# A change to a kernel

A Trainium2 kernel in Tile for eight cores. Each change is traced through the code before it is run; then its result is given, and at the end why.

## The inputs

From the reference program:

~~~python
kernel_name = 'mk_decoder_preln_d1_seqx_r4_0e44dd'
~~~

The reference program's inputs, by name, type and shape, before any split over the cores:

~~~text
x: bfloat16 [4, 512, 256]
ctx_768: bfloat16 [4, 512, 192]
L0_attn_Wq: bfloat16 [256, 256]
L0_attn_Wk: bfloat16 [256, 256]
L0_attn_Wv: bfloat16 [256, 256]
L0_attn_Wo: bfloat16 [256, 256]
L0_attn_bo: bfloat16 [256]
L0_xattn_Wq: bfloat16 [256, 256]
L0_xattn_bq: bfloat16 [256]
L0_xattn_Wkv: bfloat16 [192, 512]
L0_xattn_bkv: bfloat16 [512]
L0_xattn_Wo: bfloat16 [256, 256]
L0_xattn_bo: bfloat16 [256]
L0_ffn_gate_weight: bfloat16 [8, 256]
L0_ffn_ln_gamma: bfloat16 [256]
L0_ffn_ln_beta: bfloat16 [256]
L0_ffn_wi: bfloat16 [8, 256, 1024]
L0_ffn_wo: bfloat16 [8, 1024, 256]
L0_ffn_conf_w1: bfloat16 [128, 256]
L0_ffn_conf_b1: bfloat16 [128]
L0_ffn_conf_w2: bfloat16 [1, 128]
L0_ffn_conf_b2: bfloat16 [1]
L0_ffn_comp_w: bfloat16 [1, 256]
L0_ffn_comp_b: bfloat16 [1]
~~~

## The kernel

This version passes the check below. Parts that the changes do not touch are left out, as marked.

~~~python
import numpy as np
import ml_dtypes
import concourse.bass as bass
import concourse.tile as tile
from concourse import mybir
BF = mybir.dt.bfloat16
F32 = mybir.dt.float32
F16 = mybir.dt.float16
I32 = mybir.dt.int32
U32 = mybir.dt.uint32
ALU = mybir.AluOpType
ACTF = mybir.ActivationFunctionType
AX = mybir.AxisListType
NH = 16
EPS = 1e-5
NB = 11
ALLC = [list(range(8))]
def input_shard_spec():
    return {
        "x": (("core_a", "core_b"), None, None),
        "ctx_768": (("core_a", "core_b"), None, None),
    }
def host_tables():
# ... lines 24 to 54 left out
    e8 = np.tile(np.arange(8)[None, :], (128, 1))
    tc0 = np.concatenate(
        [np.eye(128), tri, np.ones((128, 128)), mh, 8.0 - e8, np.tile(np.arange(160)[None, :], (128, 1))], axis=1
# ... lines 58 to 65 left out
def kernel(tc, ins, outs):
# ... lines 67 to 78 left out
    ):
        cache = {}
        def t(name, shape, dt=BF):
            if name not in cache:
                cache[name] = sb.tile(shape, dt, name=name)
            return cache[name]
        def psc(shape=(128, 1024), dt=F32):
            return ps.tile(list(shape), dt, name="sc", tag="sc")
        def pm(shape, dt=F32):
            return ps.tile(shape, dt, name="m", tag="m")
        def po(shape, dt=F32):
            return ps.tile(shape, dt, name="o", tag="o")
# ... lines 91 to 142 left out
        wi = t("wi", [128, 8, 2, 1024])
# ... lines 144 to 159 left out
        V = t("V", [128, 4, NH, 17])
# ... lines 161 to 166 left out
        def swap_weights(i, cp_):
            s4 = wqkv[:, i].rearrange("p k (a two) -> p k a two", two=2)
            d4 = wsw[:, i].rearrange("p k (a two) -> p k a two", two=2)
            cp_(d4[:, :, :, 0], s4[:, :, :, 1])
            cp_(d4[:, :, :, 1], s4[:, :, :, 0])
# ... lines 172 to 192 left out
        KT = t("KT", [128, 2, 512])
# ... lines 194 to 197 left out
        def s1_stats(u):
            st = t(f"st1{u}", [128, 2, 6], F32)
            mv = t(f"mv1{u}", [128, 2, 2], F32)
            for i in range(2):
                nc.vector.bn_stats(out=st[:, i], in_=xs[:, u, i])
            for i in range(2):
                nc.vector.bn_aggr(out=mv[:, i], in_=st[:, i])
            rs = t(f"rs1{u}", [128, 2], F32)
            nc.scalar.activation(rs[:], mv[:, :, 1], ACTF.Ln, bias=epsb[:, 0:1])
            nc.scalar.activation(rs[:], rs[:], ACTF.Exp, scale=-0.5)
            return mv, rs
        def s1_norm(u, mv, rs):
            for i in range(2):
                nc.vector.tensor_scalar(
                    out=xn[:, u, i], in0=xs[:, u, i], scalar1=mv[:, i, 0:1], scalar2=rs[:, i : i + 1], op0=ALU.subtract, op1=ALU.mult
                )
        def s1_transpose(u):
            sp = po([128, 2, 128])
            for k in range(2):
                for i in range(2):
                    nc.tensor.matmul(sp[:, k], lhsT=xn[:, u, i, k * 128 : (k + 1) * 128], rhs=sel[:, i], start=(i == 0), stop=(i == 1))
            nc.scalar.copy(xq[:, u], sp[:])
            for i in range(2):
                pt = pm([128, 2, 128], BF)
                for k in range(2):
                    nc.tensor.transpose(pt[:, k], xn[:, u, i, k * 128 : (k + 1) * 128], ident)
                nc.scalar.copy(xnT[:, :, 2 * u : 2 * u + 2, i, :], pt[:].rearrange("p k (a j) -> p k a j", a=2))
        def s1_qproj(u):
            qp = po([128, 2, 2, 128])
            for ct in range(2):
                for s in range(2):
                    w = wqkv[:, 0] if s == 0 else wsw[:, 0]
                    for k in range(2):
                        nc.tensor.matmul(
                            qp[:, ct, s], lhsT=w[:, k, ct * 128 : (ct + 1) * 128], rhs=xq[:, u, k], start=(k == 0), stop=(k == 1)
                        )
            return qp
        def s1_qrope(u, qp):
            tq = wk.tile([128, 2, 2, 128], BF, name="tq")
            nc.vector.tensor_tensor(
                out=tq[:], in0=qp[:], in1=tabq[:, u, None].to_broadcast([128, 2, 2, 128]), op=ALU.mult
            )
            nc.vector.tensor_tensor(out=qr[:, u], in0=tq[:, :, 0], in1=tq[:, :, 1], op=ALU.add)
        def s1_kproj(u, ct, kp):
            for s in range(2):
                w = wqkv[:, 1] if s == 0 else wsw[:, 1]
                for k in range(2):
                    nc.tensor.matmul(
                        kp[:, s],
                        lhsT=w[:, k, ct * 128 : (ct + 1) * 128],
                        rhs=xnT[:, k, 2 * u : 2 * u + 2],
                        start=(k == 0),
                        stop=(k == 1),
                    )
        def s1_krope(u, ct, kp):
            tk = wk.tile([128, 2, 256], BF, name="tk")
            nc.vector.tensor_tensor(out=tk[:], in0=kp, in1=tabk[:, u], op=ALU.mult)
            nc.vector.tensor_tensor(out=KT[:, ct, 256 * u : 256 * u + 256], in0=tk[:, 0], in1=tk[:, 1], op=ALU.add)
        def s1_v(u):
            vp = pm([128, 2, 256])
            for j in range(2):
                for k in range(2):
                    nc.tensor.matmul(vp[:, j], lhsT=xnT[:, k, 2 * u + j], rhs=wqkv[:, 2, k], start=(k == 0), stop=(k == 1))
            nc.scalar.copy(V[:, 2 * u : 2 * u + 2, :, 0:16], vp[:].rearrange("p j (h d) -> p j h d", d=16))
        def g_kv1():
            ks = [pm([128, 2, 256])]
            s1_kproj(1, 0, ks[0])
            yield
            s1_krope(1, 0, ks[0][:])
            ks.append(pm([128, 2, 256]))
            s1_kproj(1, 1, ks[1])
            yield
            s1_krope(1, 1, ks[1][:])
            s1_v(1)
        Pb = t("Pb", [128, 4, 8, 128])
        pcount = [0]
        last_exp = [None]
        rcs = t("rcs", [128, 2, 2, NH], F32)
        def make_chunks(a, u):
            if a == 0:
                kts = [[0]] if u == 0 else [[0, 1], [2]]
                cs = [[(ct, kt, 0)] for g in kts for ct in range(2) for kt in g]
                cs.append([(0, 2 * u + 1, 64), (1, 2 * u + 1, 64)])
            else:
                cs = [[(ct, kt, 0)] for ct in range(2) for kt in range(4)]
            ph = {"a": a, "u": u, "total": sum(len(c) for c in cs) * 8, "n": 0, "O": None}
            return [(ph, c, i == len(cs) - 1) for i, c in enumerate(cs)]
        def scores(chunk):
            ph, c, _ = chunk
# ... lines 287 to 289 left out
            for ct, kt, q0 in c:
                w = 128 - q0
                K, Q = (KT, QTm) if a == 0 else (K2T, Q2m)
                hw = 512 // w
                for h0 in range(0, 8, hw):
                    hn = min(8, hw)
                    nc.tensor.matmul(
                        sc[:, n : n + hn * w],
# ... lines 298 to 302 left out
                    n += hn * w
            return sc
        def expo(chunk, sc):
            ph, c, _ = chunk
            u = ph["u"]
            if c[0][2] == 0:
                P = Pb[:, pcount[0] % 4]
                pcount[0] += 1
                last_exp[0] = nc.scalar.activation(P.rearrange("p h q -> p (h q)"), sc[:], ACTF.Exp, scale=0.25)
                return [P], (P[:, :, 0:64] if ph["a"] == 0 and c[0][1] == 2 * u else None)
            P = Ph[u]
            v = P[:].rearrange("p c h q -> p (c h) q")[:, :, 64:128]
            nc.scalar.activation(v, sc[:].rearrange("p (c q) -> p c q", q=64), ACTF.Exp, scale=0.25)
            return [P[:, 0], P[:, 1]], v
        def cut(v):
            if v is not None:
                n = v.shape[1]
                nc.vector.tensor_tensor(out=v, in0=v, in1=mdiag[:, None, :].to_broadcast([128, n, 64]), op=ALU.mult)
        def pv(chunk, Ps):
            ph, c, _ = chunk
            if ph["O"] is None:
                ph["O"] = po([128, NH, 17])
            Vt = V if ph["a"] == 0 else V2
            for (ct, kt, q0), P in zip(c, Ps):
                for h in range(8):
# ... lines 328 to 336 left out
        def attention(chunks, sides, sides2, late):
            one, two, pending = [], [], []
            done = StopIteration
            scs = [scores(chunks[0]), scores(chunks[1])]
            for i, c in enumerate(chunks):
                Ps, v = expo(c, scs[i])
                one += [f() for f in sides.get(i, [])]
                two += [f() for f in sides2.get(i, [])]
                one = [g for g in one if next(g, done) is not done]
                two = [g for g in two if next(g, done) is not done]
                if i + 2 < len(chunks):
                    scs.append(scores(chunks[i + 2]))
                cut(v)
                pending.append((c, Ps))
                keep_last = v is not None and not c[2]
                while len(pending) > (1 if keep_last else 0):
                    pv(*pending.pop(0))
                two = [g for g in two if next(g, done) is not done]
                late(i)
            for g in one + two:
                run(g)
        def run(g):
            for _ in g:
                pass
        def attn_slow(a, u, mbt):
            O = po([128, NH, 17])
            Vt = V if a == 0 else V2
            for hd in range(NH):
                ct, h = hd // 8, hd % 8
                sp = pm([128, 512])
                if a == 0:
                    nc.tensor.matmul(sp[:], lhsT=QTm[:, u, ct, h, :], rhs=KT[:, ct, :], start=True, stop=True)
                else:
                    nc.tensor.matmul(sp[:], lhsT=Q2m[:, u, ct, h, :], rhs=K2T[:, ct, :], start=True, stop=True)
                ss = wk.tile([128, 512], F32, name="ss", bufs=1)
                if a == 0:
                    nc.vector.tensor_tensor(out=ss[:], in0=sp[:], in1=mbt[:, u, :], op=ALU.add)
                else:
                    nc.vector.tensor_copy(ss[:], sp[:])
                mx = wk.tile([128, 1], F32, name="mx", bufs=1)
                nc.vector.tensor_reduce(out=mx[:], in_=ss[:], axis=AX.X, op=ALU.max)
                nc.vector.tensor_scalar(out=mx[:], in0=mx[:], scalar1=-0.25, scalar2=None, op0=ALU.mult)
                pp = xnT[:, 0].rearrange("p a b j -> p (a b j)")
                nc.scalar.activation(pp, ss[:], ACTF.Exp, scale=0.25, bias=mx[:])
                tp = pm([128, 4, 128], BF)
                for kt in range(4):
                    nc.tensor.transpose(tp[:, kt], pp[:, kt * 128 : (kt + 1) * 128], ident)
                pT = xnT[:, 1].rearrange("p a b j -> p a (b j)")
                nc.vector.tensor_copy(pT, tp[:])
                for kt in range(4):
                    nc.tensor.matmul(O[:, hd, :], lhsT=pT[:, kt], rhs=Vt[:, kt, hd, :], start=(kt == 0), stop=(kt == 3))
            return O
        def g_norm(a, u, getO, wo_i, res_in, res_out):
            if a == 1:
                nc.gpsimd.tensor_tensor(out=x2b[:, u], in0=x2[:, u], in1=bo2[:], op=ALU.add)
            O = getO()
            rc = rcs[:, a, u]
            nc.vector.reciprocal(rc, O[:, :, 16])
            cxh = wk.tile([128, NH, 16], BF, name="cxh")
# ... lines 396 to 398 left out
            yield
            pt = pm([128, 2, 128], BF)
            cf2 = cxh[:].rearrange("p h d -> p (h d)")
            for k in range(2):
                nc.tensor.transpose(pt[:, k], cf2[:, k * 128 : (k + 1) * 128], ident)
            cT = wk.tile([128, 2, 128], BF, name="cT")
            nc.vector.tensor_copy(cT[:], pt[:])
            yield
            yp = pm([128, 256])
            for k in range(2):
                nc.tensor.matmul(yp[:], lhsT=cT[:, k], rhs=w3[:, wo_i, k], start=(k == 0), stop=(k == 1))
            nc.vector.tensor_tensor(out=res_out, in0=yp[:], in1=res_in, op=ALU.add)
        x2 = t("x2", [128, 2, 256], F32)
        x2b = t("x2b", [128, 2, 256], F32)
        x3 = t("x3", [128, 2, 256], F32)
        xb = t("xb", [128, 2, 256], F32)
        colT = t("colT", [128, 26], F32)
        bo2 = t("bo2", [128, 256], F32)
        def g_q2(u):
# ... lines 418 to 423 left out
            yield
            nc.scalar.activation(rs[:], mv[:, 1:2], ACTF.Ln, bias=epsb[:, 0:1])
            nc.scalar.activation(rs[:], rs[:], ACTF.Exp, scale=-0.5)
            yield
            xn2 = wk.tile([128, 256], BF, name="xn2")
# ... lines 429 to 431 left out
            yield
            pt = pm([128, 2, 128], BF)
            for k in range(2):
                nc.tensor.transpose(pt[:, k], xn2[:, k * 128 : (k + 1) * 128], ident)
            xT = wk.tile([128, 2, 128], BF, name="xT")
            nc.vector.tensor_copy(xT[:], pt[:])
            yield
            qp = pm([128, 2, 128])
            for ct in range(2):
                for k in range(2):
# ... lines 442 to 444 left out
            q2 = wk.tile([128, 2, 128], BF, name="q2")
            for ct in range(2):
                nc.vector.tensor_scalar(
                    out=q2[:, ct], in0=qp[:, ct], scalar1=colT[:, 4 + ct : 5 + ct], scalar2=None, op0=ALU.add
                )
            mask8("g", Q2m[:, u, 1], q2[:, 1])
# ... lines 451 to 453 left out
        def g_norm34(u):
# ... lines 455 to 461 left out
            yield
            nc.scalar.activation(rs[:, 0:1], mv[:, 1:2], ACTF.Ln, scale=1.0 + EPS, bias=epsb[:, 1:2])
            nc.scalar.activation(rs[:, 2:3], mv[:, 1:2], ACTF.Ln, bias=epsb[:, 0:1])
            nc.scalar.activation(rs[:, 1:2], rs[:, 0:1], ACTF.Exp, scale=-0.5)
            nc.scalar.activation(rs[:, 3:4], rs[:, 2:3], ACTF.Exp, scale=-0.5)
            yield
            nc.vector.tensor_scalar(
                out=z[:, u], in0=x3[:, u], scalar1=mv[:, 0:1], scalar2=rs[:, 1:2], op0=ALU.subtract, op1=ALU.mult
            )
            yield
            pt = pm([128, 2, 128], BF)
            for k in range(2):
                nc.tensor.transpose(pt[:, k], z[:, u, k * 128 : (k + 1) * 128], ident)
            zT = wk.tile([128, 2, 128], BF, name="zT")
            nc.vector.tensor_copy(zT[:], pt[:])
            yield
            lp = pm([128, 8])
            for k in range(2):
                nc.tensor.matmul(lp[:], lhsT=zT[:, k], rhs=gwg[:, k], start=(k == 0), stop=(k == 1))
            l = t(f"l{u}", [128, 8], F32)
            nc.vector.tensor_tensor(out=l[:], in0=lp[:], in1=gateb[:], op=ALU.add)
            gating(u, l)
        def g_norm34_dve(u):
# ... lines 485 to 492 left out
            xc = wk.tile([128, 256], BF, name="xc", bufs=1)
            nc.vector.tensor_scalar(out=va[:, 0:1], in0=mv[:, 1:2], scalar1=1.0 + EPS, scalar2=EPS * EPS, op0=ALU.mult, op1=ALU.add)
            nc.vector.tensor_scalar(out=va[:, 1:2], in0=mv[:, 1:2], scalar1=EPS, scalar2=None, op0=ALU.add)
            nc.vector.tensor_scalar(out=xc[:], in0=x3[:, u], scalar1=mv[:, 0:1], scalar2=None, op0=ALU.subtract)
            nc.vector.tensor_scalar(
                out=y[:].bitcast(I32), in0=va[:].bitcast(I32), scalar1=-0.5, scalar2=1597463007.0, op0=ALU.mult, op1=ALU.add
            )
            def step():
                nc.vector.tensor_tensor(out=a[:], in0=va[:], in1=y[:], op=ALU.mult)
                nc.vector.scalar_tensor_tensor(out=a[:], in0=a[:], scalar=-0.5, in1=y[:], op0=ALU.mult, op1=ALU.mult)
                nc.vector.scalar_tensor_tensor(out=y[:], in0=a[:], scalar=1.5, in1=y[:], op0=ALU.add, op1=ALU.mult)
            step()
            yield
            pt = pm([128, 2, 128], BF)
            for k in range(2):
                nc.tensor.transpose(pt[:, k], xc[:, k * 128 : (k + 1) * 128], ident)
            zT = wk.tile([128, 2, 128], BF, name="zT")
            nc.vector.tensor_copy(zT[:], pt[:])
            step()
            step()
            yield
            lp = pm([128, 8])
            for k in range(2):
                nc.tensor.matmul(lp[:], lhsT=zT[:, k], rhs=gwg[:, k], start=(k == 0), stop=(k == 1))
            l = t(f"l{u}", [128, 8], F32)
            nc.vector.scalar_tensor_tensor(out=l[:], in0=lp[:], scalar=y[:, 0:1], in1=gateb[:], op0=ALU.mult, op1=ALU.add)
            gating(u, l)
            nc.vector.tensor_scalar(
                out=z[:, u], in0=x3[:, u], scalar1=mv[:, 0:1], scalar2=y[:, 0:1], op0=ALU.subtract, op1=ALU.mult
            )
        def residual(u):
            mv, r3 = fr[u][0:2]
            xr = wk.tile([128, 256], F32, name="xr", bufs=1)
            nc.vector.tensor_scalar(
                out=xr[:], in0=x3[:, u], scalar1=mv[:, 0:1], scalar2=r3, op0=ALU.subtract, op1=ALU.mult
            )
            nc.gpsimd.tensor_tensor(out=resid[:, u], in0=x3[:, u], in1=xr[:], op=ALU.add)
        gwg = t("gwg", [128, 2, 8])
        gwb = t("gwb", [128, 2, 8])
# ... lines 532 to 536 left out
        def gating(u, lp):
            oh = ohc[:, 8 * u : 8 * u + 8]
            m = t(f"gm{u}", [128, 2], F32)
            nc.vector.tensor_reduce(out=m[:, 0:1], in_=lp[:], axis=AX.X, op=ALU.max)
            v = t(f"gv{u}", [128, 8], F32)
            nc.vector.scalar_tensor_tensor(out=v[:], in0=lp[:], scalar=m[:, 0:1], in1=w8, op0=ALU.is_equal, op1=ALU.mult)
            mv = t(f"gmv{u}", [128, 1], F32)
            nc.vector.tensor_reduce(out=mv[:], in_=v[:], axis=AX.X, op=ALU.max)
            nc.vector.tensor_scalar(out=oh, in0=v[:], scalar1=mv[:, 0:1], scalar2=None, op0=ALU.is_equal)
            lgs[u] = (lp, m)
        lgs = {}
        def weight(u):
            lp, m = lgs[u]
            lg = t(f"lg{u}", [128, 8], F32)
            nc.vector.tensor_scalar(out=lg[:], in0=lp[:], scalar1=m[:, 0:1], scalar2=None, op0=ALU.subtract)
            th = t(f"th{u}", [128, 2, 8], F32)
            nc.scalar.activation(th[:, 0], lg[:], ACTF.Tanh, scale=0.5)
            nc.gpsimd.tensor_scalar(out=th[:, 1], in0=th[:, 0], scalar1=-1.0, scalar2=1.0, op0=ALU.mult, op1=ALU.add)
            nc.vector.reciprocal(th[:, 1], th[:, 1])
            sm = t(f"sm{u}", [128, 1], F32)
            nc.vector.scalar_tensor_tensor(
                out=th[:, 0], in0=th[:, 0], scalar=1.0, in1=th[:, 1], op0=ALU.add, op1=ALU.mult, accum_out=sm[:]
            )
            nc.vector.reciprocal(wgt[:, u : u + 1], sm[:])
        def route(u):
            oh = ohc[:, 8 * u : 8 * u + 8]
            rk = pm([128, 2, 8])
            nc.tensor.matmul(rk[:, 0], lhsT=tri, rhs=oh, start=True, stop=True)
            nc.tensor.matmul(rk[:, 1], lhsT=ones, rhs=oh, start=True, stop=True)
            P = t(f"Pm{u}", [128, 384])
            r = t(f"rt{u}", [128, 4], F32)
            sc8 = t(f"sc8{u}", [128, 8], F32)
            nc.vector.scalar_tensor_tensor(
                out=sc8[:], in0=rk[:, 0], scalar=1.0, in1=oh, op0=ALU.mult, op1=ALU.mult, accum_out=r[:, 0:1]
            )
            nc.vector.scalar_tensor_tensor(
                out=P[:, 0:256].rearrange("p (e j) -> p e j", e=8),
                in0=iota32[:, None, :].to_broadcast([128, 8, 32]),
                scalar=r[:, 0:1],
                in1=oh[:, :, None].to_broadcast([128, 8, 32]),
                op0=ALU.is_equal,
                op1=ALU.mult,
            )
            return [rk, r, P]
        def gather(u, P, s0, s1, XT):
            gp = po([128, 2, s1 - s0])
            for k in range(2):
                nc.tensor.matmul(gp[:, k], lhsT=z[:, u, k * 128 : (k + 1) * 128], rhs=P[:, s0:s1], start=True, stop=True)
            n = s1 - s0
            for a0 in range(0, n, 128):
                a1 = min(n, a0 + 128)
                for k in range(2):
                    nc.vector.tensor_scalar(
                        out=XT[:, k, s0 + a0 : s0 + a1],
                        in0=gp[:, k, a0:a1],
                        scalar1=colT[:, k : k + 1],
                        scalar2=colT[:, 2 + k : 3 + k],
                        op0=ALU.mult,
                        op1=ALU.add,
                    )
        zer = t("zer", [128, 8], F32)
        nc.gpsimd.memset(zer[:], 0.0)
        def g_extras(u, rk, r, P):
            oh = ohc[:, 8 * u : 8 * u + 8]
            xe = t(f"xe{u}", [128, 4, 8], F32)
            nE = xe[:, 3]
            nc.vector.tensor_copy(nE, rk[:, 1])
            nc.vector.tensor_scalar(out=r[:, 2:3], in0=r[:, 0:1], scalar1=31.5, scalar2=-1000.0, op0=ALU.is_lt, op1=ALU.mult)
            nc.vector.tensor_scalar(out=xe[:, 0], in0=nE, scalar1=32.5, scalar2=None, op0=ALU.is_gt)
            yield
            nc.vector.scalar_tensor_tensor(out=xe[:, 0], in0=nE, scalar=64.5, in1=xe[:, 0], op0=ALU.is_gt, op1=ALU.add)
            nc.vector.scalar_tensor_tensor(out=xe[:, 0], in0=nE, scalar=96.5, in1=xe[:, 0], op0=ALU.is_gt, op1=ALU.add)
            nc.vector.tensor_tensor_scan(out=xe[:, 1], data0=xe[:, 0], data1=zer[:], initial=0.0, op0=ALU.add, op1=ALU.add)
            yield
            xid = t(f"xid{u}", [128, 4], F32)
            tmp8 = t(f"tmp8{u}", [128, 3, 8], F32)
            for k in range(3):
                nc.vector.tensor_scalar(
                    out=tmp8[:, k], in0=xe[:, 1], scalar1=float(k) + 0.5, scalar2=None, op0=ALU.is_lt, op1=ALU.add, accum_out=xid[:, k : k + 1]
                )
            xidi = t(f"xidi{u}", [128, 3], I32)
            nc.vector.tensor_tensor(out=xe[:, 2], in0=xe[:, 1], in1=xe[:, 0], op=ALU.subtract)
            nc.vector.tensor_scalar(out=xidi[:], in0=xid[:, 0:3], scalar1=7.0, scalar2=None, op0=ALU.min)
            yield
            sc8 = t(f"sc8{u}", [128, 8], F32)
            nc.vector.scalar_tensor_tensor(
                out=sc8[:], in0=xe[:, 2], scalar=32.0, in1=oh, op0=ALU.mult, op1=ALU.mult, accum_out=r[:, 1:2]
            )
            nc.vector.tensor_scalar(
                out=r[:, 3:4], in0=r[:, 0:1], scalar1=r[:, 1:2], scalar2=r[:, 2:3], op0=ALU.add, op1=ALU.add
            )
            nc.vector.tensor_scalar(out=P[:, 256:384], in0=iotaX, scalar1=r[:, 3:4], scalar2=None, op0=ALU.is_equal)
        def flat(ap, pat):
            return ap.rearrange(pat)
        alias = {
            (0, 0): flat(Q2m[:, 0], "p a h q -> p (a h q)"),
            (0, 1): flat(Q2m[:, 1], "p a h q -> p (a h q)"),
            (0, 2): (flat(xs[:], "p a b d -> p (a b d)"), flat(cx[:], "p a d -> p (a d)")),
            (1, 0): (flat(wkv[:], "p k d -> p (k d)"), flat(wsw[:], "p a k d -> p (a k d)")),
            (1, 1): flat(Ph[0][:], "p c h q -> p (c h q)"),
            (1, 2): flat(Ph[1][:], "p c h q -> p (c h q)"),
        }
        def spare(u, which, k):
            if u == 0:
                w = wix[:, k] if which == 0 else wox[:, k].rearrange("p (h i) d -> p h (i d)", h=2)
                return [w[:, 0], w[:, 1]]
            w = alias[(which, k)]
            return list(w) if isinstance(w, tuple) else [w[:, 0:1024], w[:, 1024:2048]]
        def spare_weights(u):
            xidi = t(f"xidi{u}", [128, 3], I32)
            for k in range(3):
                s = spare(u, 0, k)
                if u == 0:
                    ev = nc.values_load(xidi[0:1, k : k + 1], engines=(mybir.EngineType.SP,), min_val=0, max_val=7)
                    nc.sync.dma_start(out=wix[:, k], in_=wi[:, bass.ds(ev, 1)].rearrange("p o k i -> p (o k) i"))
                else:
                    ev = nc.values_load(xidi[0:1, k : k + 1], engines=(mybir.EngineType.DVE,), min_val=0, max_val=7)
                    for h in range(2):
                        nc.vector.tensor_copy(s[h], wi[:, bass.ds(ev, 1), h].rearrange("p o i -> p (o i)"))
            for k in range(3):
                s = spare(u, 1, k)
                ev = nc.values_load(xidi[0:1, k : k + 1], engines=(mybir.EngineType.Pool,), min_val=0, max_val=7)
                for h in range(2):
                    nc.gpsimd.tensor_copy(s[h], wo[:, bass.ds(ev, 1), 4 * h : 4 * h + 4].rearrange("p o i d -> p (o i d)"))
        def w_up(u, b, k, i):
            if b < 8:
                return wi[:, b, k, i * 128 : (i + 1) * 128]
            return spare(u, 0, b - 8)[k][:, i * 128 : (i + 1) * 128]
        def w_down(u, b, i):
            if b < 8:
                return wo[:, b, i]
            return spare(u, 1, b - 8)[i // 4][:, (i % 4) * 256 : (i % 4 + 1) * 256]
        def combine_matrix(u):
            P = fr[u][4]
            pt = pm([128, 3, 128], BF)
            for g in range(3):
                nc.tensor.transpose(pt[:, g], P[:, g * 128 : (g + 1) * 128], ident)
            PT = t(f"PT{u}", [128, 3, 128])
            nc.vector.tensor_copy(PT[:], pt[:])
        hTs = [t(f"hT{u}", [128, NB, 8, 32]) for u in range(2)]
        XTs = [t(f"XT{u}", [128, 2, 352]) for u in range(2)]
        def blocks_of(g):
            return list(range(4 * g, min(NB, 4 * g + 4)))
        def g_up(u, g, hold):
            hp = psc([128, 4, 8, 32])
            hold[(u, g)] = hp
            for j, b in enumerate(blocks_of(g)):
                for i in range(8):
                    for k in range(2):
                        nc.tensor.matmul(
                            hp[:, j, i],
                            lhsT=w_up(u, b, k, i),
                            rhs=XTs[u][:, k, b * 32 : (b + 1) * 32],
                            start=(k == 0),
                            stop=(k == 1),
                        )
                    yield
        def gelu(u, g, hold):
            nb = len(blocks_of(g))
            nc.scalar.activation(
                hTs[u][:, 4 * g : 4 * g + nb].rearrange("p b i s -> p (b i s)"),
                hold[(u, g)][:, 0:nb].rearrange("p b i s -> p (b i s)"),
                ACTF.Gelu,
            )
        def down(u, g):
            nb = len(blocks_of(g))
            yp = pm([128, 256])
            for i in range(8):
                for j, b in enumerate(blocks_of(g)):
                    nc.tensor.matmul(
                        yp[32 * j : 32 * j + 32, :],
                        lhsT=hTs[u][:, b, i],
                        rhs=w_down(u, b, i),
                        start=(i == 0),
                        stop=(i == 7),
                        tile_position=(0, 32 * j),
                    )
            nc.vector.tensor_copy(Ys[u][0 : 32 * nb, g], yp[0 : 32 * nb])
        Ys = [t(f"Y{u}", [128, 3, 256]) for u in range(2)]
        for u in range(2):
            nc.gpsimd.memset(Ys[u][96:128, 2], 0.0)
        def g_front(u):
            yield from (g_norm34(u) if u == 0 else g_norm34_dve(u))
            yield
            fr[u] += route(u)
            yield
            gather(u, fr[u][4], 0, 256, XTs[u])
        def ohcount():
            rflat = rcs[:].rearrange("p a u h -> p (a u h)")
            lt = t("lt", [128, 64], F32)
            nc.vector.tensor_scalar(out=lt[:], in0=rflat, scalar1=1e25, scalar2=None, op0=ALU.is_lt)
            sf = t("sf", [128, 64], F32)
            cnt = t("cnt", [128, 1], F32)
            nc.vector.scalar_tensor_tensor(
                out=sf[:], in0=rflat, scalar=1e-30, in1=lt[:], op0=ALU.is_gt, op1=ALU.mult, accum_out=cnt[:]
            )
            nc.vector.tensor_copy(ohc[:, 16:17], cnt[:])
# ... lines 734 to 737 left out
        ov = out[:, :, :].rearrange("b (u j two) d -> u j b two d", u=2, two=2)
        def exchange_onehots():
            with tc.collective(replica_groups=ALLC, shared_outs=[ohall[:]], sems=1) as cc:
                (recv,) = cc.sems
                cc.remote_dma_broadcast_einops(ohall[:], ohc[:], remote_sem=recv, repeat="R p f -> S p R f")
                cc.wait_inc(recv, 16, acquire=[ohall[:]])
        def capacity():
            om = t("om", [128, 2, 8, 16])
            os_ = t("os", [128, 2, 16])
            for a in range(2):
                nc.vector.tensor_tensor(
                    out=om[:, a], in0=ohall[:, :, 0:16], in1=cf[:, 8 * a : 8 * a + 8, None].to_broadcast([128, 8, 16]), op=ALU.mult
                )
                with nc.allow_low_precision("sums of at most eight one-hots are exact"):
                    nc.vector.tensor_reduce(out=os_[:, a], in_=om[:, a].rearrange("p r f -> p f r"), axis=AX.X, op=ALU.add)
            rg = pm([128, 2, 8])
            for u in range(2):
                seq = [(tri, ohc[:, 8 * u : 8 * u + 8]), (trip, os_[:, 1, 8 * u : 8 * u + 8])]
                seq += [(ones, os_[:, 0, 0:8]), (ones, os_[:, 0, 8:16])]
                if u == 1:
                    seq += [(ones, ohc[:, 0:8]), (ones, os_[:, 1, 0:8])]
                for i, (l, r) in enumerate(seq):
                    nc.tensor.matmul(rg[:, u], lhsT=l, rhs=r, start=(i == 0), stop=(i == len(seq) - 1))
            for u in range(2):
                kk = wk.tile([128, 8], F32, name="kk")
                nc.vector.tensor_scalar(out=kk[:], in0=rg[:, u], scalar1=511.5, scalar2=None, op0=ALU.is_lt)
                nc.vector.scalar_tensor_tensor(
                    out=kk[:], in0=kk[:], scalar=1.0, in1=ohc[:, 8 * u : 8 * u + 8], op0=ALU.mult, op1=ALU.mult, accum_out=keep[:, u : u + 1]
                )
        def finish(u):
            PT, Y = cache[f"PT{u}"], Ys[u]
            nc.vector.tensor_tensor(out=keep[:, u : u + 1], in0=keep[:, u : u + 1], in1=wgt[:, u : u + 1], op=ALU.mult)
            cp = po([128, 256])
            for g in range(3):
                nc.tensor.matmul(cp[:], lhsT=PT[:, g], rhs=Y[:, g], start=(g == 0), stop=(g == 2))
            nc.vector.scalar_tensor_tensor(
                out=fin[:, u], in0=cp[:], scalar=keep[:, u : u + 1], in1=resid[:, u], op0=ALU.mult, op1=ALU.add
            )
        def output(u):
            with tc.collective(replica_groups=ALLC, shared_outs=[every[u]], sems=1) as cc:
                (recv,) = cc.sems
                cc.remote_dma_broadcast_einops(every[u], fin[:, u], remote_sem=recv, repeat="R p f -> S p R f")
                cc.wait_inc(recv, 16, acquire=[every[u]])
            ev_ = every[u].rearrange("p (b two) d -> p b two d", two=2)
            if u == 0:
                nc.sync.dma_start(out=ov[u], in_=ev_)
            else:
                nc.sync.dma_start(out=ov[u, :, 0:2], in_=ev_[:, 0:2])
                nc.scalar.dma_start(out=ov[u, :, 2:4], in_=ev_[:, 2:4])
        hold = {}
        def moe_tail(between, fill):
            for n in between:
                for _ in range(n):
                    next(fill, None)
            exchange_onehots()
            gelu(0, 0, hold)
            down(0, 0)
            run(fill)
            gelu(0, 1, hold)
            gather(0, fr[0][4], 256, 352, XTs[0])
            down(0, 1)
            ext = g_extras(1, *fr[1][2:5])
            run(g_up(1, 0, hold))
            gelu(1, 0, hold)
            run(ext)
            run(g_up(0, 2, hold))
            gelu(0, 2, hold)
            gather(1, fr[1][4], 256, 352, XTs[1])
            combine_matrix(0)
            capacity()
            weight(0)
            residual(0)
            spare_weights(1)
            run(g_up(1, 1, hold))
            gelu(1, 1, hold)
            down(0, 2)
            finish(0)
            output(0)
            weight(1)
            residual(1)
            down(1, 0)
            run(g_up(1, 2, hold))
            gelu(1, 2, hold)
            combine_matrix(1)
            down(1, 1)
            down(1, 2)
            finish(1)
            output(1)
        def g_ckv():
            ptc = pm([128, 26], BF)
            nc.tensor.transpose(ptc[:], rows[:], ident[0:26, 0:26])
            nc.vector.tensor_copy(colT[:], ptc[:])
            gate_setup()
            yield
            cxT = xs[:].rearrange("p a b (c d) -> p a (b c) d", d=128)
            for kt in range(4):
                if kt == 2:
                    yield
                pt = pm([128, 2, 128], BF)
                for k in range(2):
                    nc.tensor.transpose(pt[:, k], cx[:, kt, k * 128 : (k + 1) * 128], ident)
                nc.scalar.copy(cxT[:, :, kt], pt[:])
            for ct in range(2):
                yield
                kp = pm([128, 512])
                for k in range(2):
                    nc.tensor.matmul(kp[:], lhsT=wkv[:, k, ct * 128 : (ct + 1) * 128], rhs=cxT[:, k], start=(k == 0), stop=(k == 1))
                nc.scalar.activation(K2T[:, ct], kp[:], ACTF.Identity, bias=colT[:, 6 + ct : 7 + ct])
            for kt2 in range(2):
                yield
                vp = pm([128, 2, 256])
                for j in range(2):
                    for k in range(2):
                        nc.tensor.matmul(vp[:, j], lhsT=cxT[:, k, 2 * kt2 + j], rhs=wkv[:, k, 256:512], start=(k == 0), stop=(k == 1))
                nc.scalar.copy(V2[:, 2 * kt2 : 2 * kt2 + 2, :, 0:16], vp[:].rearrange("p j (h d) -> p j h d", d=16))
            yield
            nc.gpsimd.memset(V2[:, :, :, 16:17], 1.0)
            bvb = t("bvb", [128, 2, 128])
            for k in range(2):
                nc.gpsimd.tensor_copy(bvb[:, k], colT[:, 24 + k : 25 + k].to_broadcast([128, 128]))
            bp = pm([128, 256])
            for k in range(2):
                nc.tensor.matmul(bp[:], lhsT=bvb[:, k], rhs=w3[:, 2, k], start=(k == 0), stop=(k == 1))
            nc.vector.tensor_tensor(out=bo2[:], in0=bp[:], in1=bob[:, 1], op=ALU.add)
            gate_bias()
        def gate_setup():
            for k in range(2):
                nc.gpsimd.tensor_scalar(
                    out=gwg[:, k], in0=colT[:, 8 + 8 * k : 16 + 8 * k], scalar1=colT[:, k : k + 1], scalar2=1.0, op0=ALU.mult, op1=ALU.mult
                )
                nc.gpsimd.tensor_copy(gwb[:, k], colT[:, 8 + 8 * k : 16 + 8 * k])
                nc.gpsimd.tensor_copy(bbc[:, k], colT[:, 2 + k : 3 + k].to_broadcast([128, 128]))
        def gate_bias():
            gp = pm([128, 8])
            for k in range(2):
                nc.tensor.matmul(gp[:], lhsT=bbc[:, k], rhs=gwb[:, k], start=(k == 0), stop=(k == 1))
            nc.vector.tensor_copy(gateb[:], gp[:])
        E = mybir.EngineType
        if True:
# ... lines 877 to 898 left out
            mask8("g", QTm[:, 1, 1], qr[:, 1, 1])
            mask8("v", QTm[:, 1, 0], qr[:, 1, 0])
            for u in range(2):
                nc.gpsimd.tensor_tensor(out=xb[:, u], in0=xo[:, u], in1=bob[:, 0], op=ALU.add)
            phases = [make_chunks(a, u) for a in range(2) for u in range(2)]
            OP = [p[0][0] for p in phases]
            def g_chain(u):
                yield from g_norm(0, u, lambda: OP[u]["O"], 0, xb[:, u], x2[:, u])
                yield from g_q2(u)
            def g_chain3(u):
                yield from g_norm(1, u, lambda: OP[2 + u]["O"], 2, x2b[:, u], x3[:, u])
                yield from g_front(u)
                if u == 0:
                    yield from g_extras(0, *fr[0][2:5])
                    spare_weights(0)
            def g_fill():
                yield from g_up(0, 0, hold)
                yield from g_up(0, 1, hold)
            fill = g_fill()
            def late(i):
                if i == 24:
                    for _ in range(12):
                        next(fill)
            attention(
                sum(phases, []),
                {0: [g_kv1], 1: [g_ckv]},
                {3: [lambda: g_chain(0)], 10: [lambda: g_chain(1)], 18: [lambda: g_chain3(0)]},
                late,
            )
            def between():
                with tc.issue_after(last_exp[0].ins):
                    nc.scalar.preload_act_table_set("gelu_and_others")
                gaps = iter([10, 8, 20, 6, 30, 8, 8])
                for n, _ in enumerate(g_chain3(1)):
                    if n == 1:
                        ohcount()
                    yield next(gaps, 8)
            moe_tail(between(), fill)
        tc.no_sync_barrier()
        pc = pm([128, 8])
        nc.tensor.matmul(pc[:], lhsT=ones, rhs=ohall[:, :, 16], start=True, stop=True)
        tot = t("tot", [1, 1], F32)
        nc.vector.tensor_reduce(out=tot[:], in_=pc[0:1, :], axis=AX.X, op=ALU.add)
        flag = t("flag", [1, 1], I32)
        nc.vector.tensor_copy(flag[:], tot[:])
        rv = nc.values_load(flag[0:1, 0:1], min_val=0, max_val=65536)
        with tc.If(rv < 65536):
            mbt = cx[:].rearrange("p a b -> p (a b)").rearrange("p (a b) -> p a b", a=2)
            nc.sync.dma_start(out=mbt, in_=mb_d[bass.ds(hh, 1)].rearrange("o p u w -> (o p) u w"))
            for u in range(2):
                run(g_norm(0, u, lambda: attn_slow(0, u, mbt), 0, xb[:, u], x2[:, u]))
                run(g_q2(u))
            for u in range(2):
                run(g_norm(1, u, lambda: attn_slow(1, u, None), 2, x2b[:, u], x3[:, u]))
                run(g_front(u))
                if u == 0:
                    run(g_extras(0, *fr[0][2:5]))
                    spare_weights(0)
            ohcount()
            def both():
                yield from g_up(0, 0, hold)
                yield from g_up(0, 1, hold)
            moe_tail([0], both())
~~~

## The check

Each version is built for the chip and then run in the instruction-level simulator with its race detector on. The run must end, and the outputs must be finite and agree with the reference within bounds. A version can fail by a data race, a semaphore race, a deadlock, NaN or inf, wrong values, a read of memory that it has not written, or a refusal by the build. The simulator fills memory that was never written with NaN and refuses most reads of bytes that still belong to an earlier tile. Tile gives a tile its slot at its first write; tiles of one tag take their slots in the order in which the code first writes them, while other ready work may be reordered; a deadlock over slots is found when the kernel is built. The race detector takes semaphore waits and drains, with what follows from them, as order. Queue order serves between TensorE's matmuls and transposes, except in the row-tile case below; on another engine it does not order a compute instruction's write after an earlier compute instruction's read, whatever the distance. It also counts as data races, when nothing orders them, two engines on one PSUM bank and 32-partition quadrant, reads included; two matmuls from different row tiles of one tiling mode into one bank and quadrant; and two Pool instructions in which different Q7 cores both read or both write the same 16 partitions, the cores being counted from each operand's start partition. A wait on an engine's compute instruction covers its earlier compute instructions. Most reads of SBUF or PSUM bytes last written under another tensor's name are refused, padding included.

## Change 1, to the kernel above

~~~diff
--- before.py
+++ after.py
@@ -509,7 +509,6 @@
             zT = wk.tile([128, 2, 128], BF, name="zT")
             nc.vector.tensor_copy(zT[:], pt[:])
             step()
-            step()
             yield
             lp = pm([128, 8])
             for k in range(2):
@@ -577,30 +576,22 @@
                 op0=ALU.is_equal,
                 op1=ALU.mult,
             )
+            nc.vector.tensor_copy(t(f"xe{u}", [128, 4, 8], F32)[:, 3], rk[:, 1])
             return [rk, r, P]
         def gather(u, P, s0, s1, XT):
             gp = po([128, 2, s1 - s0])
             for k in range(2):
                 nc.tensor.matmul(gp[:, k], lhsT=z[:, u, k * 128 : (k + 1) * 128], rhs=P[:, s0:s1], start=True, stop=True)
-            n = s1 - s0
-            for a0 in range(0, n, 128):
-                a1 = min(n, a0 + 128)
-                for k in range(2):
-                    nc.vector.tensor_scalar(
-                        out=XT[:, k, s0 + a0 : s0 + a1],
-                        in0=gp[:, k, a0:a1],
-                        scalar1=colT[:, k : k + 1],
-                        scalar2=colT[:, 2 + k : 3 + k],
-                        op0=ALU.mult,
-                        op1=ALU.add,
-                    )
+            nc.vector.tensor_scalar(
+                out=XT[:, 0, s0:s1], in0=gp[:, 0], scalar1=colT[:, 0:1], scalar2=colT[:, 2:3], op0=ALU.mult, op1=ALU.add
+            )
+            nc.scalar.activation(XT[:, 1, s0:s1], gp[:, 1], ACTF.Identity, scale=colT[:, 1:2], bias=colT[:, 3:4])
         zer = t("zer", [128, 8], F32)
         nc.gpsimd.memset(zer[:], 0.0)
         def g_extras(u, rk, r, P):
             oh = ohc[:, 8 * u : 8 * u + 8]
             xe = t(f"xe{u}", [128, 4, 8], F32)
             nE = xe[:, 3]
-            nc.vector.tensor_copy(nE, rk[:, 1])
             nc.vector.tensor_scalar(out=r[:, 2:3], in0=r[:, 0:1], scalar1=31.5, scalar2=-1000.0, op0=ALU.is_lt, op1=ALU.mult)
             nc.vector.tensor_scalar(out=xe[:, 0], in0=nE, scalar1=32.5, scalar2=None, op0=ALU.is_gt)
             yield
@@ -646,13 +637,12 @@
             xidi = t(f"xidi{u}", [128, 3], I32)
             for k in range(3):
                 s = spare(u, 0, k)
+                ev = nc.values_load(xidi[0:1, k : k + 1], engines=(mybir.EngineType.SP,), min_val=0, max_val=7)
                 if u == 0:
-                    ev = nc.values_load(xidi[0:1, k : k + 1], engines=(mybir.EngineType.SP,), min_val=0, max_val=7)
                     nc.sync.dma_start(out=wix[:, k], in_=wi[:, bass.ds(ev, 1)].rearrange("p o k i -> p (o k) i"))
                 else:
-                    ev = nc.values_load(xidi[0:1, k : k + 1], engines=(mybir.EngineType.DVE,), min_val=0, max_val=7)
                     for h in range(2):
-                        nc.vector.tensor_copy(s[h], wi[:, bass.ds(ev, 1), h].rearrange("p o i -> p (o i)"))
+                        nc.sync.dma_start(out=s[h], in_=wi[:, bass.ds(ev, 1), h].rearrange("p o i -> p (o i)"))
             for k in range(3):
                 s = spare(u, 1, k)
                 ev = nc.values_load(xidi[0:1, k : k + 1], engines=(mybir.EngineType.Pool,), min_val=0, max_val=7)
@@ -668,11 +658,11 @@
             return spare(u, 1, b - 8)[i // 4][:, (i % 4) * 256 : (i % 4 + 1) * 256]
         def combine_matrix(u):
             P = fr[u][4]
-            pt = pm([128, 3, 128], BF)
+            pt = po([128, 3, 128], BF)
             for g in range(3):
                 nc.tensor.transpose(pt[:, g], P[:, g * 128 : (g + 1) * 128], ident)
             PT = t(f"PT{u}", [128, 3, 128])
-            nc.vector.tensor_copy(PT[:], pt[:])
+            nc.scalar.copy(PT[:], pt[:])
         hTs = [t(f"hT{u}", [128, NB, 8, 32]) for u in range(2)]
         XTs = [t(f"XT{u}", [128, 2, 352]) for u in range(2)]
         def blocks_of(g):
@@ -690,7 +680,7 @@
                             start=(k == 0),
                             stop=(k == 1),
                         )
-                    yield
+                    yield 54
         def gelu(u, g, hold):
             nb = len(blocks_of(g))
             nc.scalar.activation(
@@ -698,9 +688,9 @@
                 hold[(u, g)][:, 0:nb].rearrange("p b i s -> p (b i s)"),
                 ACTF.Gelu,
             )
-        def down(u, g):
+        def g_down(u, g):
             nb = len(blocks_of(g))
-            yp = pm([128, 256])
+            yp = po([128, 256])
             for i in range(8):
                 for j, b in enumerate(blocks_of(g)):
                     nc.tensor.matmul(
@@ -711,7 +701,11 @@
                         stop=(i == 7),
                         tile_position=(0, 32 * j),
                     )
-            nc.vector.tensor_copy(Ys[u][0 : 32 * nb, g], yp[0 : 32 * nb])
+                yield 130
+            if (u, g) == (1, 2):
+                nc.vector.tensor_copy(Ys[u][0 : 32 * nb, g], yp[0 : 32 * nb])
+            else:
+                nc.scalar.copy(Ys[u][0 : 32 * nb, g], yp[0 : 32 * nb])
         Ys = [t(f"Y{u}", [128, 3, 256]) for u in range(2)]
         for u in range(2):
             nc.gpsimd.memset(Ys[u][96:128, 2], 0.0)
@@ -785,42 +779,51 @@
                 nc.sync.dma_start(out=ov[u, :, 0:2], in_=ev_[:, 0:2])
                 nc.scalar.dma_start(out=ov[u, :, 2:4], in_=ev_[:, 2:4])
         hold = {}
-        def moe_tail(between, fill):
-            for n in between:
-                for _ in range(n):
-                    next(fill, None)
-            exchange_onehots()
+        def g_first():
+            yield from g_up(0, 0, hold)
             gelu(0, 0, hold)
-            down(0, 0)
-            run(fill)
+            yield from g_up(0, 1, hold)
             gelu(0, 1, hold)
+            yield from g_down(0, 0)
+            combine_matrix(0)
+            yield 200
             gather(0, fr[0][4], 256, 352, XTs[0])
-            down(0, 1)
+            yield 100
+            yield from g_down(0, 1)
+        def take(g, ns):
+            while ns > 0:
+                n = next(g, None)
+                if n is None:
+                    return
+                ns -= n
+        def moe_tail(chain, gaps, fill):
+            for i, _ in enumerate(chain):
+                take(fill, gaps[i])
+            weight(0)
+            residual(0)
+            take(fill, 1e9)
             ext = g_extras(1, *fr[1][2:5])
+            run(g_up(0, 2, hold))
+            gelu(0, 2, hold)
             run(g_up(1, 0, hold))
             gelu(1, 0, hold)
             run(ext)
-            run(g_up(0, 2, hold))
-            gelu(0, 2, hold)
+            spare_weights(1)
             gather(1, fr[1][4], 256, 352, XTs[1])
-            combine_matrix(0)
             capacity()
-            weight(0)
-            residual(0)
-            spare_weights(1)
             run(g_up(1, 1, hold))
             gelu(1, 1, hold)
-            down(0, 2)
+            run(g_down(0, 2))
             finish(0)
             output(0)
             weight(1)
             residual(1)
-            down(1, 0)
+            combine_matrix(1)
+            run(g_down(1, 0))
             run(g_up(1, 2, hold))
             gelu(1, 2, hold)
-            combine_matrix(1)
-            down(1, 1)
-            down(1, 2)
+            run(g_down(1, 1))
+            run(g_down(1, 2))
             finish(1)
             output(1)
         def g_ckv():
@@ -911,10 +914,7 @@
                 if u == 0:
                     yield from g_extras(0, *fr[0][2:5])
                     spare_weights(0)
-            def g_fill():
-                yield from g_up(0, 0, hold)
-                yield from g_up(0, 1, hold)
-            fill = g_fill()
+            fill = g_first()
             def late(i):
                 if i == 24:
                     for _ in range(12):
@@ -925,15 +925,16 @@
                 {3: [lambda: g_chain(0)], 10: [lambda: g_chain(1)], 18: [lambda: g_chain3(0)]},
                 late,
             )
-            def between():
-                with tc.issue_after(last_exp[0].ins):
-                    nc.scalar.preload_act_table_set("gelu_and_others")
-                gaps = iter([10, 8, 20, 6, 30, 8, 8])
+            with tc.issue_after(last_exp[0].ins):
+                nc.scalar.preload_act_table_set("gelu_and_others")
+            def second():
                 for n, _ in enumerate(g_chain3(1)):
                     if n == 1:
                         ohcount()
-                    yield next(gaps, 8)
-            moe_tail(between(), fill)
+                    if n == 4:
+                        exchange_onehots()
+                    yield
+            moe_tail(second(), [500, 400, 1800, 700, 1300, 700, 700, 700], fill)
         tc.no_sync_barrier()
         pc = pm([128, 8])
         nc.tensor.matmul(pc[:], lhsT=ones, rhs=ohall[:, :, 16], start=True, stop=True)
@@ -955,7 +956,5 @@
                     run(g_extras(0, *fr[0][2:5]))
                     spare_weights(0)
             ohcount()
-            def both():
-                yield from g_up(0, 0, hold)
-                yield from g_up(0, 1, hold)
-            moe_tail([0], both())
+            exchange_onehots()
+            moe_tail([], [], g_first())
~~~

### Trace

1. The hunks, in order.
   - `g_norm34_dve`: three Newton steps become two, on `y`, `a` and `va`.
   - `route`: gains a DVE copy of `rk[:, 1]` into `xe{u}[:, 3]`; `g_extras` loses that copy.
   - `gather`: one DVE op for k=0 and one ACT Identity for k=1, both reading `gp` (tag "o").
   - `spare_weights(1)`: DVE copies become SP DMAs into the aliased buffers.
   - `combine_matrix`: `pt` moves from tag "m" to "o" and is evacuated by ACT.
   - `g_up`: yields 54.
   - `down` becomes the generator `g_down` on tag "o", evacuated by ACT except for (1, 2).
   - `g_first`, `take`, `moe_tail`: new order of work.
   - Main body: `exchange_onehots` moves to n == 4; the preload leaves the generator.
   - Slow branch: `exchange_onehots()` then `moe_tail([], [], g_first())`.

2. Newton steps. One `step()` runs before the first yield and one after `zT`. A bit-trick start is off by about 3.5e-2; with e → 1.5e², the error goes to about 1.8e-3, then about 5e-6. `l` is built from bf16 `xc` and `zT`, which are far coarser (about 4e-3), so two steps do not decide values.

3. `xe`. Could `xe{u}[:, 3]` be read under another name or before it is written? `t(f"xe{u}", [128, 4, 8], F32)` goes through `cache`, so `route` and `g_extras` get the same tile. `route(u)` precedes `g_extras(u)` on both paths. `rk` keeps its "m" slot for a shorter time than before. The DVE copy from PSUM to F32 is legal.

4. `gather` and the bank. `gp` is [128, 2, 256] fp32 = 2048 bytes, exactly one bank, so the DVE read of `gp[:, 0]` and the ACT read of `gp[:, 1]` share bank and quadrants. The Trainium skill states that two reads on different engines collide there too. The statements carry no explicit order. They are, however, a same-bank pair of two engines within one tensor, and Tile serializes any such pair with a semaphore, reads included. The collision does not arise. The columns are right: 0:256 or 256:352 for each k. ACT takes [128, 1] scale and bias operands, and Identity is already used here on PSUM input.

5. `spare_weights(1)` shapes. For k=0 and 1, `s` is two 1024-element halves of `Q2m`; for k=2 it is `xs` flat (2·2·256 = 1024) and `cx` flat (4·256 = 1024). The source `wi[:, bass.ds(ev, 1), h]` is [128, 1, 1024], flattened to [128, 1024]. Would the DMA cast, which HWDGE cannot do? `xs` and `cx` take part in bf16 matmuls and bf16 transposes, and serve as bf16 `lhsT` in `w_up`; `wi` is BF by default. No cast. Each partition moves a contiguous 2 KiB run, far from any descriptor limit. `xidi` is written in `run(ext)`, which now precedes `spare_weights(1)`. Tile makes `g_up(1, 2)` wait for the DMA, and makes the DMA wait for earlier readers of `Q2m`, `xs` and `cx`.

6. The fill by hand. `late(24)` takes 12 of the 32 steps of `g_up(0, 0)`, leaving 20 + 32 = 52 steps of 54.
   - Gap 500 takes 10, gap 400 takes 8, gap 1800 takes 34: total 52.
   - Gap 700 emits `gelu(0, 1)` and takes 6 steps of `g_down(0, 0)`.
   - Gap 1300 takes the last 2 (260), the copy and `combine_matrix(0)` (460), `gather` (560), then 6 steps of `g_down(0, 1)` (1340).
   - Gap 700 at n = 5 ends the fill.
   Every yield in `g_first` is a number, so `take` never stops early on a bare None.

7. Slots of tag "o". Can an open `yp` block a tile that its own later matmuls must follow? While a `g_down` is open, only the chain interleaves, and its sole "o" tile is the final `gather(1, ...)`. Under the printed gaps the fill has ended by then; even if it were open, there would be two live tiles, and the passing attention already holds one `O` while the chain's `gather` takes another. Inside `g_first`, each "o" tile is closed before the next is written. In `moe_tail`, `g_down`, `finish`, `combine_matrix` and `gather` run one after another. `O` of the last phase is read at the chain's first step, before `yp` exists. No cycle.

8. Gap count and the place of n == 4. Printed yields of `g_chain3(1)`: two in `g_norm`, two in `g_norm34_dve`, then one before `route` and one after, n = 0..5. So n = 4 falls after `gating(1)`, which writes `ohc[:, 8:16]`; `ohcount` at n = 1 wrote column 16. `gaps` has 8 entries for 6 indices. Parts of `g_norm` and `g_norm34_dve` are left out; no hidden yield is assumed.

9. Exchange. `ohc` is complete when sent and nothing printed writes it later. `capacity()` reads `ohall` after `wait_inc(recv, 16, acquire=[ohall[:]])`. Every core issues exchange, `output(0)`, `output(1)` in the same order, so no cross-core cycle appears. In the slow branch `ohcount()` precedes the exchange.

10. `combine_matrix(0)`. It reads `P[:, 256:384]`, written by the last part of `g_extras(0)`. In the fast path `attention` runs its remaining generators out before the fill gets past `g_up(0, 0)`; in the slow branch `run(g_extras(0, ...))` comes first. The bf16 transpose has 128 columns, unit step. ACT reads the finished `pt`.

11. `g_down` internals. `tile_position=(0, 32 * j)` gives column tiles only, one quadrant each, with one start per quadrant at i = 0. Interleaved chain matmuls go to other banks. The copy covers `0 : 32 * nb`; rows 96:128 of group 2 stay zero from the memset. No unwritten PSUM is read.

12. Remaining order. `g_up(0, 2)` needs `XTs[0][:, :, 256:352]`, written in the fill. `g_up(1, 2)` follows `gather(1, ..., 256, 352)` and `spare_weights(1)`. `weight(0)` and `residual(0)` need only `lgs[0]`, `fr[0]` and `x3`. PSUM tag "sc" is rotated one group at a time, each `gelu` following its `g_up`.

13. Weighing. No step leaves a fault. The riskiest new access is the pair of reads of one full bank by DVE and ACT in `gather`, closed because both go through the one tile `gp`, whose same-bank accesses Tile orders. The next risk is n == 4, which the printed yields place after `gating(1)`. The forecast is that the version passes.

Verdict before the run: it passes the check (chance of passing: 83 in 100).

### Result

The version passed the check.

## Why change 1 passed

A near version read memory that it had not written, or went out of bounds:

~~~text
concourse.bass_interp.WorkerFailure: Worker process crashed during simulation: 5 (exit code 1), 7 (exit code 1)
Worker 5 raised RuntimeError: Attempt to read data for sbuf tensor ohc_219 (id: 51) accessed memory that's partially uninitialized
(The other workers' errors are in this exception's `raised`, and on stderr.)
~~~

From that version to this one:

~~~diff
--- before.py
+++ after.py
@@ -932,7 +932,7 @@
                     if n == 1:
                         ohcount()
+                    if n == 4:
+                        exchange_onehots()
                     yield
-                    if n == 3:
-                        exchange_onehots()
             moe_tail(second(), [500, 400, 1800, 700, 1300, 700, 700, 700], fill)
         tc.no_sync_barrier()
~~~

The easiest place to break is the send of `ohc`. The old `moe_tail` called `exchange_onehots()` only after `for n in between` had run the whole of `g_chain3(1)`. The change moves the call inside that chain, so a count of yields now decides whether `ohc[:, 8:16]` exists when it is sent.

The printed yields are two in `g_norm`, two in `g_norm34_dve`, one in `g_front` before `route` and one after it. `gating(1)`, whose `oh` is `ohc[:, 8 * u : 8 * u + 8]`, is traced between index 3 and index 4. `if n == 4: exchange_onehots()` stands before `yield`, so it is reached after that write. Columns 0 to 7 come from `gating(0)` in `attention`, and column 16 from `ohcount()` at `n == 1`.

The near version called it after its own `yield` for `n == 3`. That resumes before the chain is asked for item 4, so the broadcast reads all of `ohc` with columns 8 to 15 unwritten. The message names this tensor: `ohc_219` "partially uninitialized". The rule that decides comes from the check: a version can fail by a read of memory that it has not written. The column is inferred, since the message names only the tensor. In the slow branch `run(g_front(u))` and `ohcount()` both precede the call.

On a chip. No chip run of this version is shown, and a pass in the simulator leaves that open.

The trace in hindsight. The forecast was right. Step 8 decided it, placing `n == 4` after `gating(1)`; step 13 named it only as the second risk, behind the bank shared in `gather`. Step 8 rested on left-out parts of `g_norm` and `g_norm34_dve` holding no yield. The two runs settle that: a hidden yield there would have put `gating(1)` after the exchange in this version too. The recounted fill agrees: 10 + 8 + 34 = 52 steps, then 6 of `g_down(0, 0)`. The pass also settles, for the simulator, the two-engine read of `gp` and the "o" slots, whose `bufs` is not printed. One clause of step 9 is too broad: "nothing printed writes it later" holds on the fast path, but the slow branch writes `ohc` again through `gating` and `ohcount()` before its own exchange.

To carry over. When a send is moved into a generator-driven loop, count the yields and note on which side of the loop's own `yield` the call stands, then check that every column of the sent tile is written by that point.
